# A change to a kernel

A Trainium2 kernel in Tile for eight cores. Each change is traced through the code before it is run; then its result is given, and at the end why.

## The inputs

From the reference program:

~~~python
kernel_name = 'mk_flamingo_gated_d1_seqx_r4_cf25af'
~~~

The reference program's inputs, by name, type and shape, before any split over the cores:

~~~text
x: bfloat16 [16, 512, 256]
ctx_512: bfloat16 [16, 1601, 128]
g_xattn: bfloat16 [1]
g_ffn: bfloat16 [1]
L0_xattn_Wk: bfloat16 [256, 256]
L0_xattn_bk: bfloat16 [256]
L0_xattn_Wq: bfloat16 [256, 256]
L0_xattn_bq: bfloat16 [256]
L0_xattn_Wv: bfloat16 [256, 256]
L0_xattn_bv: bfloat16 [256]
L0_xattn_Wck: bfloat16 [128, 256]
L0_xattn_bck: bfloat16 [256]
L0_xattn_Wcq: bfloat16 [256, 256]
L0_xattn_bcq: bfloat16 [256]
L0_xattn_Wcv: bfloat16 [128, 256]
L0_xattn_bcv: bfloat16 [256]
L0_xattn_Wp: bfloat16 [256, 256]
L0_xattn_bp: bfloat16 [256]
L0_ffn_Wg: bfloat16 [256, 32]
L0_ffn_W1: bfloat16 [32, 256, 128]
L0_ffn_W2: bfloat16 [32, 128, 256]
L0_ffn_W3: bfloat16 [32, 256, 128]
L0_ffn_Ws1: bfloat16 [256, 256]
L0_ffn_Ws2: bfloat16 [256, 256]
L0_ffn_Ws3: bfloat16 [256, 256]
~~~

## The kernel

This version passes the check below. Parts that the changes do not touch are left out, as marked.

~~~python
import concourse.bass as bass
import concourse.tile as tile
from concourse import mybir
from concourse.masks import make_identity
from concourse.kernels.custom_comms.mesh import tile_mesh_allgather_device
F32 = mybir.dt.float32
BF = mybir.dt.bfloat16
I32 = mybir.dt.int32
AF = mybir.ActivationFunctionType
OP = mybir.AluOpType
AX = mybir.AxisListType
PSUM = bass.MemoryType.PSUM
DRAM = bass.MemoryType.DRAM
ET = mybir.EngineType
T, D, NKC, CC, H, E, HID = 512, 256, 1601, 128, 16, 32, 128
NKT = 13
REM = NKC - 12 * 128
TINY = 2.0**-43
BLOCKS = [(0, 0, 256), (0, 256, 256), (1, 0, 256), (1, 256, 128), (1, 384, 128)]
GROUPS = [list(range(8))]
def input_shard_spec():
    return {}
class Unit:
    lag = [1.0]
    def __init__(self, gen, now):
        self.gen, self.done = gen, False
        self.now = now
        self.step(now)
    def step(self, now):
        try:
            r = next(self.gen)
            self.cost, self.ready, self.hold = r[0], now + r[1] * self.lag[0], len(r) > 2
        except StopIteration:
            self.done = True
class Metered:
    def __init__(self, eng):
        self.eng, self.ns = eng, 0.0
    def __getattr__(self, name):
        f = getattr(self.eng, name)
        def call(*args, **kw):
            n = 1
            for d in kw.get("out", args[0] if args else None).shape[1:]:
                n *= d
            self.ns += 130 + 0.85 * n
            return f(*args, **kw)
        return call
def careful(tc, ins, out):
    nc = tc.nc
    V, S, G, PE = nc.vector, nc.scalar, nc.gpsimd, nc.tensor
    CAP = 4 * 16 * T * 4 // E
    with (
        tc.tile_pool(name="f_c", bufs=1) as cp,
        tc.tile_pool(name="f_b", bufs=1) as bp,
        tc.tile_pool(name="f_w", bufs=2) as wk,
        tc.tile_pool(name="f_pS", bufs=1, space=PSUM) as pS,
        tc.tile_pool(name="f_pM", bufs=2, space=PSUM) as pM,
        tc.tile_pool(name="f_pA", bufs=1, space=PSUM) as pA,
    ):
        def ps(dt=F32):
            return pM.tile([128, 512] if dt == F32 else [128, 1024], dt, name="fm", tag="fm")[:]
        w = {}
        for nm in ("Wk", "Wq", "Wcq", "Wv", "Wck", "Wcv"):
            a = ins["L0_xattn_" + nm]
            w[nm] = cp.tile([128, a.shape[0] // 128, D], BF, name="f" + nm)
            nc.sync.dma_start(out=w[nm][:], in_=a.rearrange("(p c) f -> p c f", p=128))
        wp = cp.tile([128, 2, D], BF, name="fWp")
        nc.sync.dma_start(out=wp[:], in_=ins["L0_xattn_Wp"].rearrange("(c p) f -> p c f", p=128))
        wg = cp.tile([128, 2, E], BF, name="fWg")
        nc.sync.dma_start(out=wg[:], in_=ins["L0_ffn_Wg"].rearrange("(p c) e -> p c e", p=128))
        w1 = cp.tile([128, E + 2, 2, HID], BF, name="fw1")
        w3 = cp.tile([128, E + 2, 2, HID], BF, name="fw3")
        w2 = cp.tile([128, E + 2, D], BF, name="fw2")
# ... lines 73 to 80 left out
        rows = cp.tile([128, 7, D], BF, name="frows")
        for i, nm in enumerate(("bq", "bk", "bcq", "bck", "bv", "bcv", "bp")):
            nc.sync.dma_start(out=rows[:, i, :], in_=ins["L0_xattn_" + nm].rearrange("(o f) -> o f", o=1).broadcast_to([128, D]))
        gx = cp.tile([128, 2], BF, name="fgx")
        nc.sync.dma_start(out=gx[:, 0:1], in_=ins["g_xattn"].rearrange("(o f) -> o f", o=1).broadcast_to([128, 1]))
        nc.sync.dma_start(out=gx[:, 1:2], in_=ins["g_ffn"].rearrange("(o f) -> o f", o=1).broadcast_to([128, 1]))
        tg = cp.tile([128, 2], F32, name="ftg")
        S.activation(tg[:], gx[:], AF.Tanh)
        ident = cp.tile([128, 128], BF, name="fid")
        make_identity(nc, ident[:])
        ones = cp.tile([128, 128], BF, name="fones")
        V.memset(ones[:], 1.0)
        before = cp.tile([128, 128], BF, name="fbefore")
        V.memset(before[:], 1.0)
        G.affine_select(out=before[:], in_=before[:], pattern=[[1, 128]], compare_op=OP.is_gt, fill=0.0, base=0, channel_multiplier=-1)
        neg = cp.tile([128, 4, T], F32, name="fneg")
# ... lines 97 to 99 left out
        hr = cp.tile([128, 4, 2, 16], BF, name="fhr")
        V.memset(hr[:], 0.0)
        V.memset(hr[:, :, 0, :], 1.0)
        half = cp.tile([128, 2], F32, name="fhalf")
# ... lines 104 to 107 left out
        bias = cp.tile([128, 2, 4], F32, name="fbias")
# ... lines 109 to 113 left out
        bvs = cp.tile([128, D], F32, name="fbvs")
        V.tensor_tensor(bvs[:], rows[:, 4, :], rows[:, 5, :], op=OP.add)
        bpg = cp.tile([128, D], F32, name="fbpg")
        V.tensor_scalar(bpg[:], rows[:, 6, :], tg[:, 0:1], None, op0=OP.mult)
        eps = cp.tile([128, 1], F32, name="feps")
        V.memset(eps[:], 1e-5)
        run = cp.tile([128, E], F32, name="frun")
        V.memset(run[:], 0.0)
        def norm(dst, src):
            st = wk.tile([128, 6], F32, name="fst")
            mv = wk.tile([128, 2], F32, name="fmv")
            sd = wk.tile([128, 1], F32, name="fsd")
            V.bn_stats(st[:], src)
            V.bn_aggr(mv[:], st[:])
            S.activation(sd[:], mv[:, 1:2], AF.Sqrt, bias=eps[:])
            V.reciprocal(sd[:], sd[:])
            V.tensor_scalar(dst, src, mv[:, 0:1], sd[:], op0=OP.subtract, op1=OP.mult)
        with tc.For_i(0, 16, name="f_batch") as b:
            x = bp.tile([128, 4, D], BF, name="fx")
            nc.sync.dma_start(out=x[:], in_=ins["x"][bass.ds(b, 1)].rearrange("o (t p) d -> p (o t) d", p=128))
            cx = bp.tile([128, NKT, CC], BF, name="fcx")
# ... lines 135 to 138 left out
            xT = bp.tile([128, 2, T], BF, name="fxT")
            for t in range(4):
                xn = wk.tile([128, D], BF, name="fxn")
# ... lines 142 to 146 left out
            cT = bp.tile([128, NKT * 128], BF, name="fcT")
# ... lines 148 to 151 left out
            kT = bp.tile([128, 2, T], BF, name="fkT")
            qT = bp.tile([128, 2, 4, T], BF, name="fqT")
            kcT = bp.tile([128, 2, NKT * 128], BF, name="fkcT")
            vS = bp.tile([128, 4, D], BF, name="fvS")
            vC = bp.tile([128, NKT, D], BF, name="fvC")
            for g in range(2):
                gs = slice(g * 128, g * 128 + 128)
                for nm, bi in (("Wk", 1), ("Wq", 0), ("Wcq", 2)):
# ... lines 160 to 162 left out
                    if nm == "Wk":
                        V.tensor_scalar(kT[:, g, :], mt, bias[:, g, 1:2], None, op0=OP.add)
                    else:
                        for s in range(2):
                            V.tensor_scalar(qT[:, bi // 2, 2 * g + s, :], mt, bias[:, g, bi : bi + 1], half[:, s : s + 1], op0=OP.add, op1=OP.mult)
                for k0 in range(0, NKT, 4):
                    n = min(4, NKT - k0) * 128
                    mt = ps()
                    PE.matmul(mt[:, 0:n], w["Wck"][:, 0, gs], cT[:, k0 * 128 : k0 * 128 + n], start=True, stop=True)
                    V.tensor_scalar(kcT[:, g, k0 * 128 : k0 * 128 + n], mt[:, 0:n], bias[:, g, 3:4], None, op0=OP.add)
            for t in range(4):
                mt = ps()
# ... lines 175 to 181 left out
            with tc.For_i(0, 4, name="f_tile") as t:
                yb = wk.tile([128, D], F32, name="fyb")
                qt = wk.tile([128, 2, 4, 128], BF, name="fqt")
                for sc in range(2):
                    V.tensor_copy(qt[:, sc], qT[:, sc, :, bass.ds(t * 128, 128)])
                for hd in range(H):
# ... lines 188 to 190 left out
                    for sc, kk, vv, nk in ((0, kT, vS, T), (1, kcT, vC, NKC)):
                        sp = pS.tile([128, 2048], F32, name="fS")
# ... lines 193 to 196 left out
                        if sc == 0:
                            sm = wk.tile([128, T], F32, name="fsm")
                            V.tensor_tensor(sm[:], src, neg[:, bass.ds(t, 1), :].rearrange("p o k -> p (o k)"), op=OP.add)
                            src = sm[:]
                        mx = wk.tile([128, 2], F32, name="fmx")
                        V.tensor_reduce(mx[:, 0:1], src, axis=AX.X, op=OP.max)
                        V.tensor_scalar(mx[:, 0:1], mx[:, 0:1], -0.25, None, op0=OP.mult)
                        P = wk.tile([128, NKT * 128], BF, name="fP")
                        if sc:
# ... lines 206 to 209 left out
                        PT = wk.tile([128, NKT, 128], BF, name="fPT")
# ... lines 211 to 216 left out
                        y = pA.tile([128, 16], F32, name="fy")
# ... lines 218 to 220 left out
                yh = wk.tile([128, D], BF, name="fyh")
# ... lines 222 to 225 left out
                yT = wk.tile([128, 2, 128], BF, name="fyT")
# ... lines 227 to 230 left out
                x2 = wk.tile([128, D], F32, name="fx2")
                V.scalar_tensor_tensor(x2[:], mt[:, 0:D], tg[:, 0:1], bpg[:], op0=OP.mult, op1=OP.add)
                V.tensor_tensor(x2[:], x2[:], x[:, bass.ds(t, 1), :].rearrange("p o d -> p (o d)"), op=OP.add)
                xn = wk.tile([128, D], BF, name="fxn2")
# ... lines 235 to 238 left out
                xT2 = wk.tile([128, 2, 128], BF, name="fxT2")
# ... lines 240 to 243 left out
                lg = wk.tile([128, E], F32, name="flg")
                V.tensor_copy(lg[:], mt[:, 0:E])
                mx = wk.tile([128, 8], F32, name="fmx8")
                V.max(mx[:], lg[:])
                ng = wk.tile([128, 2], F32, name="fng")
                V.tensor_scalar(ng[:, 0:1], mx[:, 0:1], -1.0, None, op0=OP.mult)
                ex = wk.tile([128, E], F32, name="fex")
                S.activation(ex[:], lg[:], AF.Exp, bias=ng[:, 0:1], accum_out=ng[:, 1:2])
                V.reciprocal(ng[:, 1:2], ng[:, 1:2])
                V.tensor_copy(mx[:, 4:8], mx[:, 0:1].broadcast_to([128, 4]))
                rp = wk.tile([128, E], F32, name="frp")
                V.match_replace(rp[:], mx[:], lg[:], 3.0e38)
                mk = wk.tile([128, E], BF, name="fmk")
# ... lines 257 to 260 left out
                rr = wk.tile([128, E], F32, name="frr")
# ... lines 262 to 264 left out
                wv = wk.tile([128, E], F32, name="fwv")
                V.scalar_tensor_tensor(wv[:], ex[:], ng[:, 1:2], rr[:], op0=OP.mult, op1=OP.mult)
                ya = wk.tile([128, D], F32, name="fya")
                V.memset(ya[:], 0.0)
                for e in range(E + 2):
                    mt = ps()
# ... lines 271 to 273 left out
                    th = wk.tile([128, 128], F32, name="fth")
                    S.activation(th[:], mt[:, 0:128], AF.Tanh, scale=0.5)
                    u = wk.tile([128, 128], F32, name="fu")
                    V.scalar_tensor_tensor(u[:], th[:], 1.0, mt[:, 0:128], op0=OP.add, op1=OP.mult)
                    v = wk.tile([128, 128], BF, name="fv")
                    V.scalar_tensor_tensor(v[:], u[:], 0.5, mt[:, 128:256], op0=OP.mult, op1=OP.mult)
                    mo = ps()
                    PE.matmul(mo[:, 0:D], v[:], w2[:, e, :], start=True, stop=True)
                    V.scalar_tensor_tensor(ya[:], mo[:, 0:D], wv[:, e : e + 1] if e < E else 1.0, ya[:], op0=OP.mult, op1=OP.add)
                o = wk.tile([128, D], BF, name="fo")
                V.scalar_tensor_tensor(o[:], ya[:], tg[:, 1:2], x2[:], op0=OP.mult, op1=OP.add)
                nc.sync.dma_start(out=out[bass.ds(b, 1)].rearrange("o q d -> (o q) d")[bass.ds(t * 128, 128), :], in_=o[:])
def kernel(tc, ins, outs):
    with tc.tile_pool(name="flag", bufs=1) as fp:
        fine = fp.tile([1, 1], I32, name="fine")
        fast(tc, ins, outs, fine)
        ok = tc.nc.values_load(fine[0:1, 0:1], min_val=0, max_val=1)
        with tc.If(ok < 1):
            careful(tc, ins, outs[0])
def fast(tc, ins, outs, fine):
    nc = tc.nc
    V, S, G, PE = Metered(nc.vector), nc.scalar, nc.gpsimd, nc.tensor
# ... lines 296 to 298 left out
    with (
        tc.tile_pool(name="const", bufs=1) as cp,
        tc.tile_pool(name="work", bufs=2) as wk,
        tc.tile_pool(name="probs", bufs=6) as pp,
        tc.tile_pool(name="dram", bufs=5, space=DRAM) as dp,
        tc.tile_pool(name="psS", bufs=3, space=PSUM) as psS,
        tc.tile_pool(name="psA", bufs=1, space=PSUM) as psA,
        tc.tile_pool(name="psM", bufs=1, space=PSUM) as psM,
        tc.manual_schedule(engines={ET.PE, ET.Activation, ET.DVE}),
    ):
        wide = [True, 0]
        def misc(dt=F32):
            if wide[0]:
                wide[1] += 1
                if wide[1] % 3 or wide[0] == 2:
                    t = psS.tile([128, 1024] if dt == F32 else [128, 2048], dt, name="S", tag="S")
                    return t[:, 0 : 512 if dt == F32 else 1024]
            return psM.tile([128, 512] if dt == F32 else [128, 1024], dt, name="m", tag="m")[:]
        xt, cx = [], []
        for b in range(2):
            t = cp.tile([128, 4, D], BF, name=f"x{b}")
            xt.append(t)
            c = cp.tile([128, NKT, CC], BF, name=f"ctx{b}")
            V.memset(c[:, 12, :], 0.0)
            cx.append(c)
        def load_batch(b):
            src = ins["x"][bass.ds(pid * 2 + b, 1)].rearrange("o (t p) d -> p (o t) d", p=128)
            nc.sync.dma_start(out=xt[b][:, 0:2], in_=src[:, 0:2])
            nc.sync.dma_start(out=xt[b][:, 2:4], in_=src[:, 2:4])
            cs = ins["ctx_512"][bass.ds(pid * 2 + b, 1)]
            for k0, k1 in ((0, 4), (4, 12)):
                nc.sync.dma_start(out=cx[b][:, k0:k1, :], in_=cs[:, k0 * 128 : k1 * 128, :].rearrange("o (t p) d -> p (o t) d", p=128))
            nc.sync.dma_start(out=cx[b][0:REM, 12, :], in_=cs[:, 1536:NKC, :].rearrange("o p d -> p (o d)"))
        wraw = {}
        def load_w(nm, q):
            w = ins["L0_xattn_" + nm]
            t = cp.tile([128, w.shape[0] // 128, D], BF, name=nm + "r")
            q.dma_start(out=t[:], in_=w.rearrange("(p c) f -> p c f", p=128))
            wraw[nm] = t
        warm = cp.tile([128, 1], F32, name="warm")
        V.memset(warm[:], 0.0)
        S.activation(warm[:], warm[:], AF.Exp)
        brow = cp.tile([4, D], BF, name="brow")
        brow2 = cp.tile([2, D], BF, name="brow2")
        def load_b(i, nm, q):
            q.dma_start(out=(brow[i : i + 1, :] if i < 4 else brow2[i - 4 : i - 3, :]), in_=ins["L0_xattn_" + nm].rearrange("(o f) -> o f", o=1))
# ... lines 345 to 357 left out
        wp = cp.tile([128, 2, D], BF, name="wp")
        nc.sync.dma_start(out=wp[:], in_=ins["L0_xattn_Wp"].rearrange("(c p) f -> p c f", p=128))
        bpb = cp.tile([128, D], BF, name="bpb")
        nc.sync.dma_start(out=bpb[:], in_=ins["L0_xattn_bp"].rearrange("(o f) -> o f", o=1).broadcast_to([128, D]))
        gx = cp.tile([128, 2], BF, name="gx")
        nc.sync.dma_start(out=gx[:, 0:1], in_=ins["g_xattn"].rearrange("(o f) -> o f", o=1).broadcast_to([128, 1]))
        nc.sync.dma_start(out=gx[:, 1:2], in_=ins["g_ffn"].rearrange("(o f) -> o f", o=1).broadcast_to([128, 1]))
        wg = cp.tile([128, 2, E], BF, name="wg")
        nc.sync.dma_start(out=wg[:], in_=ins["L0_ffn_Wg"].rearrange("(p c) e -> p c e", p=128))
        load_batch(1)
        wall = cp.tile([128, E + 2, 3 * D], BF, name="wall")
# ... lines 369 to 379 left out
        ident = cp.tile([128, 128], BF, name="ident")
        make_identity(nc, ident[:])
        tri = cp.tile([128, 2, 128], BF, name="tri")
        G.memset(tri[:], 1.0)
        G.affine_select(out=tri[:], in_=tri[:], pattern=[[0, 2], [1, 128]], compare_op=OP.is_ge, fill=0.0, base=0, channel_multiplier=-1)
        tg = cp.tile([128, 2], F32, name="tg")
        bpg = cp.tile([128, D], F32, name="bpg")
        half = cp.tile([128, 2], F32, name="half")
        hr = cp.tile([128, 4, 2, 16], BF, name="hr")
# ... lines 389 to 394 left out
        halfb = cp.tile([128, 2], BF, name="halfb")
        V.tensor_copy(halfb[:], half[:])
        bias = cp.tile([128, 2, 6], F32, name="bias")
        bvs = cp.tile([128, 2], F32, name="bvs")
        mhalf = cp.tile([128, 4], F32, name="mhalf")
        G.memset(mhalf[:], -0.5)
        def make_bias():
            for g in range(2):
                mt = misc(BF)
                PE.transpose(mt[:, 0:4], brow[:, g * 128 : (g + 1) * 128], ident[0:4, 0:4])
                V.tensor_copy(bias[:, g, 0:4], mt[:, 0:4])
        def make_bvs():
            mt = misc(BF)
            for g in range(2):
                PE.transpose(mt[:, 2 * g : 2 * g + 2], brow2[:, g * 128 : (g + 1) * 128], ident[0:2, 0:2])
            V.tensor_copy(bias[:, :, 4:6], mt[:, 0:4].rearrange("p (g i) -> p g i", g=2))
            V.tensor_tensor(bvs[:], bias[:, :, 4], bias[:, :, 5], op=OP.add)
            V.tensor_scalar(bvs[:], bvs[:], 1.0 / TINY, None, op0=OP.mult)
        def ln_stats(src, mv, t):
            st = wk.tile([128, 6], F32, name="st", bufs=4)
            V.bn_stats(st[:], src)
            V.bn_aggr(mv[:, t, :], st[:])
        def rsqrt(mv, n, gap, newton=False):
            y = wk.tile([128, 4], F32, name="rsy")
            v = wk.tile([128, 4], F32, name="rsv")
            V.tensor_scalar(v[:, 0:n], mv[:, 0:n, 1], 1e-5, None, op0=OP.add)
            if newton:
                a = wk.tile([128, 4], F32, name="rsa")
# ... lines 423 to 433 left out
        def ln_apply(dst, src, mv, y, t):
            V.tensor_scalar(dst, src, mv[:, t, 0:1], y[:, t : t + 1], op0=OP.subtract, op1=OP.mult)
        kT, kcT, vS, vC, qT, qcT, vSf, vCf = {}, {}, {}, {}, {}, {}, {}, {}
        done = set()
        def project(b):
            mv = cp.tile([128, 4, 2], F32, name=f"mv{b}")
            xn = wk.tile([128, 4, D], BF, name="xna", bufs=1)
            xT = wk.tile([128, 2, T], BF, name="xT", bufs=1)
            kT[b] = cp.tile([128, 2, T], BF, name=f"kT{b}")
            qT[b] = cp.tile([128, 4, T], BF, name=f"qT{b}")
            qcT[b] = cp.tile([128, 4, T], BF, name=f"qcT{b}")
            kcT[b] = cp.tile([128, 2, NKT * 128], BF, name=f"kcT{b}")
            vSf[b] = cp.tile([128, 4 * H * 17 + 16], BF, name=f"vS{b}")
            vCf[b] = cp.tile([128, NKT * H * 17 + 16], BF, name=f"vC{b}")
# ... lines 448 to 455 left out
            def evac(X, dst, src, bi):
                if X is S:
                    S.activation(dst, src, AF.Identity, bias=bi)
                else:
                    X.tensor_scalar(dst, src, bi, None, op0=OP.add)
            def proj(nm, g, lo, hi):
                mt = misc()
                for c in range(2):
                    if c:
                        yield hi - lo, 0, 1
                    PE.matmul(mt[:, 0 : hi - lo], wraw[nm][:, c, g * 128 : (g + 1) * 128], xT[:, c, lo:hi], start=(c == 0), stop=(c == 1))
                return mt[:, 0 : hi - lo]
            def qp(dst, nm, bi, g, lo=0, hi=T):
                mt = yield from proj(nm, g, lo, hi)
                if b == 0:
                    for s_ in range(2):
                        V.tensor_scalar(dst[:, 2 * g + s_, lo:hi], mt, bias[:, g, bi : bi + 1], half[:, s_ : s_ + 1], op0=OP.add, op1=OP.mult)
                else:
                    q_ = wk.tile([128, T], BF, name="qraw", bufs=2)
                    V.tensor_scalar(q_[:, lo:hi], mt, bias[:, g, bi : bi + 1], None, op0=OP.add)
                    for s_ in range(2):
                        G.tensor_tensor(dst[:, 2 * g + s_, lo:hi], q_[:, lo:hi], halfb[:, s_ : s_ + 1].broadcast_to([128, hi - lo]), op=OP.mult)
                for t in range(lo, hi, 256):
                    done.add((nm, b, g, t // 256))
            def kp(g, lo=0, hi=T, X=V):
                mt = yield from proj("Wk", g, lo, hi)
                evac(X, kT[b][:, g, lo:hi], mt, bias[:, g, 1:2])
                for t in range(lo, hi, 256):
                    done.add(("Wk", b, g, t // 256))
            def vproj(t2):
                mt = misc()
                for t in range(2):
                    if t:
                        yield 512, 0, 1
                    for c in range(2):
                        PE.matmul(mt[:, t * 256 : t * 256 + 256], xT[:, c, (t2 * 2 + t) * 128 : (t2 * 2 + t + 1) * 128], wraw["Wv"][:, c, :], start=(c == 0), stop=(c == 1))
                V.tensor_copy(vS[b][:, t2 * 2 : t2 * 2 + 2, :, 0:16].rearrange("p t h d -> p (t h) d"), mt.rearrange("p (th d) -> p th d", d=16))
                done.add(("Wv", b, t2 * 2))
                done.add(("Wv", b, t2 * 2 + 1))
            ctxT = wk.tile([128, NKT * 128], BF, name="ctxT", bufs=1)
            def cT(k0, X=V):
                n = min(4, NKT - k0)
                mt = misc(BF)
                for k in range(n):
                    PE.transpose(mt[:, k * 128 : (k + 1) * 128], cx[b][:, k0 + k, :], ident[:])
                if X is S:
                    S.copy(ctxT[:, k0 * 128 : (k0 + n) * 128], mt[:, 0 : n * 128])
                else:
                    V.tensor_copy(ctxT[:, k0 * 128 : (k0 + n) * 128], mt[:, 0 : n * 128])
            def kc(g, k0):
                n = min(4, NKT - k0)
                mt = misc()
                PE.matmul(mt[:, 0 : n * 128], wraw["Wck"][:, 0, g * 128 : (g + 1) * 128], ctxT[:, k0 * 128 : (k0 + n) * 128], start=True, stop=True)
                evac(S if b == 0 and g == 0 and k0 <= 4 else V, kcT[b][:, g, k0 * 128 : (k0 + n) * 128], mt[:, 0 : n * 128], bias[:, g, 3:4])
                for k in range(k0, k0 + n):
                    done.add(("Wck", b, g, k))
            def vc(k0):
                n = min(2, NKT - k0)
                mt = misc()
                for k in range(n):
                    PE.matmul(mt[:, k * 256 : k * 256 + 256], ctxT[:, (k0 + k) * 128 : (k0 + k + 1) * 128], wraw["Wcv"][:, 0, :], start=True, stop=True)
                V.tensor_copy(vC[b][:, k0 : k0 + n, :, 0:16].rearrange("p t h d -> p (t h) d"), mt[:, 0 : n * 256].rearrange("p (th d) -> p th d", d=16))
                for k in range(k0, k0 + n):
                    done.add(("Wcv", b, k))
            def ctxpart():
                for k0 in range(0, NKT, 4):
                    yield 512, 0, 1
                    cT(k0)
                    yield 512, 700
                    kc(0, k0)
                    for k in range(k0, min(NKT, k0 + 4), 2):
                        yield 512, 700
                        vc(k)
            def norm(h, gap):
                tt = (2 * h, 2 * h + 1)
                for t in tt:
                    ln_stats(xt[b][:, t, :], mv, t)
                yield 0, 700
                mvh = mv[:, 2 * h : 2 * h + 2]
                y_ = yield from rsqrt(mvh, 2, gap)
                if b == 0 and h == 0:
                    cT(0, S)
                    cT(4, S)
                for t in tt:
                    ln_apply(xn[:, t, :], xt[b][:, t, :], mvh, y_, t - 2 * h)
            def xnT(h):
                mt = misc(BF)
                mv_ = mt[:, 0:512].rearrange("p (c t) -> p c t", c=2)
                for t in (2 * h, 2 * h + 1):
                    for c in range(2):
                        PE.transpose(mv_[:, c, (t - 2 * h) * 128 : (t - 2 * h + 1) * 128], xn[:, t, :].rearrange("p (d c) -> p c d", c=2)[:, c, :], ident[:])
                V.tensor_copy(xT[:, :, 256 * h : 256 * h + 256], mv_)
            def keys(g):
                for k0 in range(0, NKT, 4):
                    if g == 0 and not (b == 0 and k0 < 8):
                        yield 512, 0, 1
                        cT(k0)
                    yield 512, 700
                    kc(g, k0)
                    if g == 0:
                        for k in range(k0, min(NKT, k0 + 4), 2):
                            yield 512, 700
                            vc(k)
# ... lines 559 to 610 left out
        def add_unit(gen, prio=2):
            u = Unit(gen, now[0])
            u.prio = prio
            units.append(u)
            units.sort(key=lambda v: v.prio)
            return u
# ... lines 617 to 640 left out
        def need(key):
            u = proj_units[key[1]]
            while key not in done:
                for o in units:
                    while o.hold and not o.done and o is not u:
                        o.step(now[0])
                u.step(now[0])
                now[0] += 600
        steps, cur, w = [], [], 0
        for bi, (b, q0, Q) in enumerate(BLOCKS):
            for g in range(4):
                segs = [(0, kt, max(0, kt * 128 - q0)) for kt in range((q0 + Q) // 128)] + [(1, kt, 0) for kt in range(NKT)]
                for si, (sc, kt, lo) in enumerate(segs):
                    last = si == len(segs) - 1
                    while lo < Q:
                        n = min(Q - lo, 512 - w)
# ... lines 657 to 665 left out
        yqs = {}
        x2s = {}
        def normalise(bi, g, acc):
            b, q0, Q = BLOCKS[bi]
            n = Q // 128
            if g == 0:
                yqs[bi] = wk.tile([128, n, D], BF, name=f"yq{n}")
            rc = wk.tile([128, 2, 2, 4], F32, name="rc")
            V.reciprocal(rc[:, 0:n], acc[:, 0:n, :, :, 16])
            ty = wk.tile([128, 2, 2, 4, 16], F32, name="ty", bufs=1)
# ... lines 676 to 681 left out
        def emit_S(st):
            sp = [psS.tile([128, 1024], F32, name="S", tag="S")[:].rearrange("p (h q) -> p h q", h=2) for _ in range(2)]
# ... lines 684 to 694 left out
        def emit_exp(st, sp):
            W = st[-1][6] + st[-1][5]
            Ps = []
            for hp in range(2):
                P = pp.tile([128, 2, 512], BF, name="P")
                Ps.append(P)
                S.activation(P[:, :, 0:W], sp[hp][:, :, 0:W], AF.Exp, scale=0.25)
            for s in st:
                if s[7]:
                    for P in Ps:
                        (V if scattering else G).tensor_tensor(P[:, :, s[6] : s[6] + 128], P[:, :, s[6] : s[6] + 128], tri[:], op=OP.mult)
            return Ps
# ... lines 707 to 710 left out
        def emit_AV():
            while avq:
# ... lines 713 to 715 left out
                if first:
                    accs[0] = psA.tile([128, 2, 2, 4, 32], F32, name="acc")
# ... lines 718 to 724 left out
        mvall = cp.tile([128, 8, 2], F32, name="mvall")
        macc = cp.tile([128, E], F32, name="macc")
        G.memset(macc[:], 0.0)
        def post(bi):
# ... lines 729 to 731 left out
            xb = wk.tile([128, n, D], F32, name=f"xb{n}", bufs=1)
# ... lines 733 to 735 left out
            yT = wk.tile([128, 2, Q], BF, name=f"yT{n}", bufs=1)
# ... lines 737 to 740 left out
            for c in range(2):
                V.tensor_scalar(yT[:, c, :], mt[:, c * Q : (c + 1) * Q], bvs[:, c : c + 1], None, op0=OP.add)
            if bi == 0:
                V.tensor_scalar(wp[:], wp[:], TINY, None, op0=OP.mult)
            yield 512, 700
            x2 = cp.tile([128, n, D], F32, name=f"x2_{bi}")
            mt = misc()
            for t in range(n):
                if t:
                    yield 512, 0, 1
                for c in range(2):
                    PE.matmul(mt[:, t * D : (t + 1) * D], yT[:, c, t * 128 : (t + 1) * 128], wp[:, c, :], start=(c == 0), stop=(c == 1))
            V.scalar_tensor_tensor(x2[:], mt[:, 0 : n * D].rearrange("p (t d) -> p t d", d=D), tg[:, 0:1], xb[:], op0=OP.mult, op1=OP.add)
            yield 0, 1000
            mv = mvall[:, 2 * bi - (bi == 4) : 2 * bi - (bi == 4) + n]
            xn = wk.tile([128, n, D], BF, name=f"xnf{n}")
# ... lines 757 to 763 left out
            xT2 = cp.tile([128, 2, Q], BF, name=f"xT2_{bi}", tag="xT2" if n == 2 else f"xT2_{bi}")[:]
# ... lines 765 to 774 left out
            lg = wk.tile([128, n, E], F32, name=f"lg{n}")
            V.tensor_copy(lg[:], mt[:, 0 : n * E].rearrange("p (t e) -> p t e", e=E))
            mx = wk.tile([128, n, 8], F32, name=f"mx{n}")
            ng = wk.tile([128, n], F32, name=f"ng{n}")
            for t in range(n):
                V.max(mx[:, t, :], lg[:, t, :])
            late = wide[0] == 2
            V.tensor_scalar(ng[:], mx[:, :, 0], -0.5 if late else -1.0, None, op0=OP.mult)
            yield 0, 2000
            ex = wk.tile([128, n, E], F32, name=f"ex{n}")
            sm = wk.tile([128, n], F32, name=f"sm{n}")
            for t in range(n):
                if late:
                    S.activation(ex[:, t, :], lg[:, t, :], AF.Tanh, scale=0.5, bias=ng[:, t : t + 1])
                    dn = wk.tile([128, E], F32, name="rp")
# ... lines 790 to 794 left out
            wv = wk.tile([128, n, E], BF, name=f"wv{n}")
            rs = wk.tile([128, n], F32, name=f"rs{n}")
            V.reciprocal(rs[:], sm[:])
            yield 0, 600
            mk = wk.tile([128, n, E], BF, name=f"mk{n}")
            for t in range(n):
                yield 0, 300
                V.tensor_copy(mx[:, t, 4:8], mx[:, t, 0:1].broadcast_to([128, 4]))
                rp = wk.tile([128, E], F32, name="rp")
# ... lines 804 to 807 left out
            if n == 1:
                yield 128, 700 if bi < 4 else 2500
                wT = wk.tile([E, Q], BF, name="wT", bufs=1)
# ... lines 811 to 813 left out
                wd = dp.tile([E, Q], BF, name=f"wd{bi}", bufs=1)
# ... lines 815 to 817 left out
                if bi == 4:
                    yield 0, 2500
                x2s[bi] = (x2, xT2, wd)
                return
            x2s[bi] = (x2, xn, mk, wv)
            if bi == 1:
                add_unit(moe((0, 1)))
# ... lines 825 to 827 left out
            for s_ in range(2):
# ... lines 829 to 835 left out
                hs = wk.tile([128, 2, 2, 128], BF, name="hs", bufs=3)
                V.tensor_copy(hs[:].rearrange("p a b c -> p (a b c)"), hp)
                yield 0, 3000
                th = wk.tile([128, 256], BF, name="th", bufs=3)
# ... lines 840 to 842 left out
                u = wk.tile([128, 256], BF, name="u")
                V.scalar_tensor_tensor(u[:], th[:], 1.0, h1, op0=OP.add, op1=OP.mult)
                g_ = wk.tile([128, 256], BF, name="vsh")
# ... lines 846 to 849 left out
            for t in range(n):
                if t:
                    yield 512, 0, 1
                for s_ in range(2):
                    PE.matmul(ym[:, t * D : (t + 1) * D], gs[s_][:, t * 128 : (t + 1) * 128], w2[:, E + s_, :], start=(s_ == 0), stop=(s_ == 1))
            V.scalar_tensor_tensor(x2[:], ym.rearrange("p (t d) -> p t d", d=D), tg[:, 1:2], x2[:], op0=OP.mult, op1=OP.add)
        ones = cp.tile([128, 128], BF, name="ones")
        G.memset(ones[:], 1.0)
        before = cp.tile([128, 128], BF, name="before")
        G.memset(before[:], 1.0)
        G.affine_select(out=before[:], in_=before[:], pattern=[[1, 128]], compare_op=OP.is_gt, fill=0.0, base=0, channel_multiplier=-1)
        e64 = cp.tile([128, E], F32, name="e64")
        G.iota(e64[:], pattern=[[64, E]], base=1, channel_multiplier=0, allow_small_or_imprecise_dtypes=True)
        pio = cp.tile([128, 1], F32, name="pio")
        G.iota(pio[:], pattern=[[0, 1]], base=0, channel_multiplier=1, allow_small_or_imprecise_dtypes=True)
        zrow = cp.tile([128, D], BF, name="zrow")
        ones_e = cp.tile([128, E], F32, name="ones_e")
        G.memset(ones_e[:], 1.0)
        moe_dram = {}
        for si, rows in ((0, 4096), (2, 3072)):
            xs = dp.tile([rows, D], BF, name=f"xs{si}", bufs=1)
            ys = dp.tile([rows, D], BF, name=f"ys{si}", bufs=1)
            moe_dram[si] = (xs, ys, rows)
        gp = [cp.tile([128, 2, 2, 128], BF, name=f"gp{i}") for i in range(3)]
# ... lines 874 to 876 left out
        def moe(bis):
            xs, ys, rows = moe_dram[bis[0]]
            tiles = [(bi, t) for bi in bis for t in range(2)]
            nT = len(tiles)
            nch = rows // 128
            nov = (nch - 16) * 2
            yield 32 * 14, 2500
            rk = misc()
            for i, (bi, t) in enumerate(tiles):
                for k in range(i):
                    PE.matmul(rk[:, i * E : (i + 1) * E], ones[:], x2s[tiles[k][0]][2][:, tiles[k][1], :], start=(k == 0), stop=False)
                PE.matmul(rk[:, i * E : (i + 1) * E], before[:], x2s[bi][2][:, t, :], start=(i == 0), stop=True)
            for k in range(nT):
                PE.matmul(rk[:, nT * E : (nT + 1) * E], ones[:], x2s[tiles[k][0]][2][:, tiles[k][1], :], start=(k == 0), stop=(k == nT - 1))
            R = wk.tile([128, 4, E], F32, name="R", bufs=1)
            R = R[:, 0:nT]
            V.tensor_copy(R, rk[:, 0 : nT * E].rearrange("p (t e) -> p t e", e=E))
            yield 0, 500, 1
            ni = wk.tile([128, E], I32, name="ni", bufs=1)
            V.tensor_scalar(ni[:], rk[:, nT * E : (nT + 1) * E], 64.0, -1.0, op0=OP.max, op1=OP.add)
            V.tensor_scalar(ni[:], ni[:], 6, None, op0=OP.logical_shift_right)
            yield 0, 500
            nf = wk.tile([128, E], F32, name="nf", bufs=1)
            V.tensor_copy(nf[:], ni[:])
            inc = wk.tile([128, E], F32, name="inc", bufs=1)
            V.tensor_tensor_scan(inc[:], ones_e[:], nf[:], 0.0, OP.mult, OP.add)
            yield 0, 500
            df = wk.tile([128, E], F32, name="df", bufs=1)
# ... lines 905 to 908 left out
            sl = wk.tile([128, 4, E], F32, name="sl", bufs=1)
# ... lines 910 to 914 left out
            yield 0, 500
            for i, (bi, t) in enumerate(tiles):
                V.tensor_tensor(sl[:, i], sl[:, i], x2s[bi][2][:, t, :], op=OP.mult)
            yield 0, 500
            top = wk.tile([128, 4, 8], F32, name="top", bufs=1)
            for i in range(nT):
                V.max(top[:, i, :], sl[:, i])
            idx = wk.tile([128, 4, 4], I32, name="idx", bufs=2)
            V.tensor_scalar(idx[:, 0:nT], top[:, 0:nT, 0:4], -1.0, None, op0=OP.add)
            yield 0, 400
            oe = wk.tile([128, 1], F32, name="oe", bufs=2)
            oj = wk.tile([128, E], F32, name="oj", bufs=1)
            V.scalar_tensor_tensor(oj[:], inc[:], pio[:, 0:1], ones_e[:], op0=OP.is_le, op1=OP.mult, accum_out=oe[:])
            oei = wk.tile([128, 1], I32, name="oei", bufs=2)
            V.tensor_scalar(oei[:], oe[:], 31.0, None, op0=OP.min)
            sc = []
            scattering.append(1)
            for i, (bi, t) in enumerate(tiles):
                for k in range(4):
                    d = nc.gpsimd.indirect_dma_start(out=xs[:], out_offset=bass.IndirectOffsetOnAxis(ap=idx[:, i, k : k + 1], axis=0), in_=x2s[bi][1][:, t, :], in_offset=None)
                    if k % 2:
                        yield 0, 400
                    for o in sc:
                        tc.declare_no_dep(d.ins, o.ins, reason="distinct slots")
                    sc.append(d)
            yield 0, 700
            w4 = wk.tile([128, 4, 4], F32, name="w4", bufs=2)
            w4j = wk.tile([128, E], F32, name="w4j", bufs=1)
            for i, (bi, t) in enumerate(tiles):
                for k in range(4):
                    if k % 2 == 0:
                        yield 0, 400
                    V.scalar_tensor_tensor(w4j[:], sl[:, i], top[:, i, k : k + 1], x2s[bi][3][:, t, :], op0=OP.is_equal, op1=OP.mult, accum_out=w4[:, i, k : k + 1])
            while not mbuf.get("read", True):
                yield 0, 300
            mbuf["read"] = False
            if "xg" not in mbuf:
                two = [cp.tile([128, 10, D], BF, name=f"xw{i}", tag=tag) for i, tag in enumerate(("kcT0", "vC0"))]
                mbuf["xg"] = [t[:, 0:4, :] for t in two] + [cp.tile([128, 4, D], BF, name="xg2", tag="x0")[:]]
                mbuf["ow"] = [cp.tile([128, 2, 3, D], BF, name=f"ow{i}", tag=tag)[:] for i, tag in enumerate(("qT0", "qcT0"))]
                mbuf["ow"] += [t[:, 4:10, :].rearrange("p (i w) d -> p i w d", i=2) for t in two]
                mbuf["ow"] += [cp.tile([128, 2, 3, D], BF, name="ow4")[:], cp.tile([128, 2, 3, D], BF, name="ow5", tag="ctx1")[:]]
                mbuf["xT"] = [cp.tile([128, 2, 512], BF, name=f"xsT{i}", tag=tag) for i, tag in enumerate(("kT0", "vS0"))]
                mbuf["yg"] = [cp.tile([128, 4, D], BF, name="yg0", tag="ctx0"), wk.tile([128, 4, D], BF, name="yg1", tag="ctxT", bufs=1)]
                yb2 = wk.tile([128, 2, 2, D], BF, name="yb", tag="xna", bufs=1)
                mbuf["yb"] = [yb2[:, 0], yb2[:, 1]] + [cp.tile([128, 2, D], BF, name=f"yb{i}")[:] for i in range(2)]
                mbuf["n"] = 0
            xg, ow, xsT, yg, yb = (mbuf[k] for k in ("xg", "ow", "xT", "yg", "yb"))
            def reload(q):
                n4 = min(4, nch - q * 4)
                nc.sync.dma_start(out=xg[q % 3][:, 0:n4], in_=xs[q * 512 : q * 512 + n4 * 128].rearrange("(k p) d -> p k d", p=128))
            def overflow_weights(j):
                for i in range(2):
                    e = nc.sync.value_load(oei[2 * j + i : 2 * j + i + 1, 0:1], min_val=0, max_val=E - 1)
                    o = ow[j % len(ow)][:, i]
                    nc.sync.dma_start(out=o.rearrange("p w d -> p (w d)"), in_=wall[:, bass.ds(e, 1), :].rearrange("p o f -> p (o f)"))
            for q in range(3):
# ... lines 972 to 974 left out
            mbuf["busy"] = True
            for j in range(len(ow)):
                overflow_weights(j)
            yield 512, 14000 if nT == 4 else 2500
            scattering.clear()
            def wt(c, i):
                if c < 16:
                    e = 2 * c + i
                    return w1[:, e], w3[:, e], w2[:, e, :]
                o = ow[(c - 16) % len(ow)][:, i]
                return o[:, 0].rearrange("p (c h) -> p c h", c=2), o[:, 1].rearrange("p (c h) -> p c h", c=2), o[:, 2, :]
            ev = {}
# ... lines 987 to 989 left out
            def after(key, ns):
                while key not in ev or now[0] < ev[key] + ns * Unit.lag[0]:
                    yield 0, 100
# ... lines 993 to 1010 left out
            def stage_h():
                for p in range(npair):
# ... lines 1013 to 1029 left out
                    hs = wk.tile([128, 2, 2, 128], BF, name="hs", bufs=3)
# ... lines 1031 to 1038 left out
            def stage_g():
                for p in range(npair):
# ... lines 1041 to 1048 left out
                    else:
                        th = wk.tile([128, 2, 128], BF, name="th", bufs=3)
                        S.activation(th[:, 0:np_], hs[:, 0, 0:np_], AF.Tanh, scale=0.5)
                        yield 0, 1800
                        u = wk.tile([128, 2, 128], BF, name="u")
# ... lines 1054 to 1061 left out
            def stage_y():
                for p in range(npair):
# ... lines 1064 to 1068 left out
                    for k in range(np_):
                        if k:
                            yield 512, 0, 1
                        for i in range(2):
                            PE.matmul(ym[:, k * D : (k + 1) * D], gt[:, k, i, :], wt(2 * p + k, i)[2], start=(i == 0), stop=(i == 1))
                    yo = yb[p % len(yb)][:, 0:np_, :]
                    (S.copy if wide[0] == 2 else V.tensor_copy)(yo, ym[:, 0 : np_ * D].rearrange("p (k d) -> p k d", d=D))
                    nc.sync.dma_start(out=ys[2 * p * 128 : (2 * p + np_) * 128].rearrange("(k p) d -> p k d", p=128), in_=yo)
                    ev["y", p] = now[0]
                    for k in range(np_):
                        j = 2 * p + k - 16
                        if 0 <= j < nch - 16 - len(ow):
                            overflow_weights(j + len(ow))
            for st in (stage_y, stage_g, stage_h, stage_t):
                add_unit(st())
            yield from after(("y", npair - 1), 0)
            mbuf["busy"] = False
            while wide[0] != 2:
                yield 0, 500
            for i, (bi, t) in enumerate(tiles):
                o = yg[i % 2]
                for k in range(4):
                    nc.gpsimd.indirect_dma_start(out=o[:, k, :], out_offset=None, in_=ys[:], in_offset=bass.IndirectOffsetOnAxis(ap=idx[:, i, k : k + 1], axis=0))
                yield 0, 6000 if i == 0 else 2000
                ya = wk.tile([128, D], F32, name="ya", bufs=1)
                V.tensor_scalar(ya[:], o[:, 0, :], w4[:, i, 0:1], None, op0=OP.mult)
                for k in range(1, 4):
                    V.scalar_tensor_tensor(ya[:], o[:, k, :], w4[:, i, k : k + 1], ya[:], op0=OP.mult, op1=OP.add)
                yield 0, 700
                if i % 2 == 0:
                    snd = wk.tile([128, 2, D], BF, name="snd", bufs=2)
                result(snd, i % 2, (bi, t), ya[:])
                if i % 2:
                    send(snd, tiles[i - 1 : i + 1])
        def ffn(bi):
            _, xT2, wd = x2s[bi]
            yield 1536, 0
            wbs = {}
            for e0 in range(0, E, 16):
                if bi == 3:
                    wbs[e0] = cp.tile([128, 16, 128], BF, name=f"wb{e0}", tag=("qT1", "qcT1")[e0 // 16])
                else:
                    wbs[e0] = wk.tile([128, 16, 128], BF, name="wb", bufs=2)
                (S if bi == 4 else nc.sync).dma_start(out=wbs[e0][:], in_=wd[e0 : e0 + 16].rearrange("(o e) q -> o (e q)", o=1).broadcast_to([128, 16 * 128]))
            if bi == 3:
                y = psA.tile([128, D], F32, name="y", tag="acc")
            else:
                y = psM.tile([128, D], F32, name="y2", tag="m")
            pend = []
            cnt = [0]
            def second():
                e, ne, g_ = pend.pop(0)
                for i in range(ne):
                    cnt[0] += 1
                    PE.matmul(y[:], g_[:, i, :], w2[:, e + i, :], start=(cnt[0] == 1), stop=(cnt[0] == E + 2))
            for e, ne in [(E, 2)] + [(e, 4) for e in range(0, E, 4)]:
                yield 512 * ne, 0
                h = psS.tile([128, 1024], F32, name="S", tag="S")[:].rearrange("p (w i q) -> p w i q", w=2, i=4)
                for i in range(ne):
                    for k, w in enumerate((w1, w3)):
                        for c in range(2):
                            PE.matmul(h[:, k, i, :], w[:, e + i, c, :], xT2[:, c, :], start=(c == 0), stop=(c == 1))
                th = pp.tile([128, 4, 128], BF, name="P", tag="P")
                S.activation(th[:, 0:ne], h[:, 0, 0:ne], AF.Silu)
                h3 = pp.tile([128, 4, 128], BF, name="P", tag="P")
                S.activation(h3[:, 0:ne], h[:, 1, 0:ne], AF.Copy)
                gm = wk.tile([128, 4, 128], BF, name="gmx", bufs=4)
                if e < E:
                    v = wk.tile([128, 4, 128], BF, name="v")
                    V.tensor_tensor(v[:], th[:], h3[:], op=OP.mult)
                    V.tensor_tensor(gm[:], v[:], wbs[e // 16 * 16][:, e % 16 : e % 16 + 4, :], op=OP.mult)
                else:
                    V.tensor_tensor(gm[:, 0:ne], th[:, 0:ne], h3[:, 0:ne], op=OP.mult)
                pend.append((e, ne, gm))
                if len(pend) > 3:
                    yield 1024, 0
                    second()
            while pend:
                yield 1024, 0
                second()
            yield 0, 0
            snd = wk.tile([128, 2, D], BF, name="snd", bufs=2)
            result(snd, 0, (bi, 0), y[:])
            send(snd, [(bi, 0)], bi == 4)
        nsent = [0]
        outq = []
        def result(snd, i, tok, y):
            V.scalar_tensor_tensor(snd[:, i, :], y, tg[:, 1:2], x2s[tok[0]][0][:, tok[1], :], op0=OP.mult, op1=OP.add)
        def send(snd, toks, last=False):
            n = len(toks)
            rcv = cp.tile([128, 8 * 512], BF, name=f"rcv{nsent[0]}", tag=("kcT1", "vC1")[nsent[0] % 2])[:, 0 : 8 * n * D].rearrange("p (r f) -> p r f", r=8)
            nsent[0] += 1
            tile_mesh_allgather_device(tc, rcv, snd[:, 0:n].rearrange("p t d -> p (t d)"), "R p f -> S p R f", replica_groups=GROUPS)
            if last:
                flush_out(True)
            for i, (bi, t) in enumerate(toks):
                b, q0, Q = BLOCKS[bi]
                o = out.rearrange("(r b) q d -> b q r d", b=2)[b, q0 + t * 128 : q0 + (t + 1) * 128]
                if last:
                    nc.sync.dma_start(out=o, in_=rcv)
                else:
                    outq.append((now[0] + 6000, o, rcv[:, :, i * D : (i + 1) * D]))
        def flush_out(all_=False):
            while outq and (all_ or now[0] >= outq[0][0]):
                _, o, r = outq.pop(0)
                nc.sync.dma_start(out=o, in_=r)
        def verdict():
            ck = cp.tile([128, E + 1], BF, name="ck")
            fc = cp.tile([128, 8], F32, name="fc")
            V.tensor_copy(ck[:, 0:E], macc[:])
            V.tensor_scalar(fc[:], mvall[:, :, 1], 0.0, None, op0=OP.mult)
            fs = cp.tile([128, 1], F32, name="fs")
            V.tensor_reduce(fs[:], fc[:], axis=AX.X, op=OP.add)
            V.tensor_copy(ck[:, E : E + 1], fs[:])
            al = cp.tile([128, 8, E + 1], BF, name="al")
            tile_mesh_allgather_device(tc, al[:], ck[:], "R p f -> S p R f", replica_groups=GROUPS)
            yield
            sm = cp.tile([128, E + 1], BF, name="cks")
# ... lines 1187 to 1190 left out
            top = cp.tile([1, 2], F32, name="ckt")
            V.tensor_reduce(top[:, 0:1], mt[0:1, 0:E], axis=AX.X, op=OP.max)
            V.tensor_tensor(top[:, 1:2], top[:, 0:1], mt[0:1, E : E + 1], op=OP.add)
            V.tensor_scalar(fine[:], top[:, 1:2], 4.0 * 16 * T * 4 / E, None, op0=OP.is_le)
        proj_units[0] = Unit(project(0), 0.0)
        need(("Wq", 0, 0, 0))
        sp = emit_S(steps[0])
        Ps = emit_exp(steps[0], sp)
        S.activation(tg[:], gx[:], AF.Tanh)
        G.tensor_scalar(bpg[:], bpb[:], tg[:, 0:1], None, op0=OP.mult)
        proj_units[0].prio = 1
        units.append(proj_units[0])
        for i in range(len(steps)):
            prev = (steps[i], Ps)
            if i + 1 < len(steps):
                if any(BLOCKS[s[0]][0] == 1 for s in steps[i + 1]) and 1 not in proj_units:
                    proj_units[1] = add_unit(project(1), 1)
# ... lines 1208 to 1223 left out
            run_units(452)
            if i + 1 < len(steps):
                Ps = emit_exp(steps[i + 1], sp)
        while avq:
# ... lines 1228 to 1232 left out
        while True:
            if not started and 3 in x2s:
                started.append(add_unit(ffn(3), 3))
            if len(started) == 1 and 4 in x2s and started[0].done:
                started.append(add_unit(ffn(4), 3))
                vd = verdict()
                next(vd)
            if not units and len(started) == 2:
                break
            run_units(300)
# ... lines 1243 to 1247 left out
~~~

## The check

Each version is built for the chip and then run in the instruction-level simulator with its race detector on. The run must end, and the outputs must be finite and agree with the reference within bounds. A version can fail by a data race, a semaphore race, a deadlock, NaN or inf, wrong values, a read of memory that it has not written, or a refusal by the build. The simulator fills memory that was never written with NaN and refuses most reads of bytes that still belong to an earlier tile. Tile gives a tile its slot at its first write; tiles of one tag take their slots in the order in which the code first writes them, while other ready work may be reordered; a deadlock over slots is found when the kernel is built.

## Change 1, to the kernel above

~~~diff
--- before.py
+++ after.py
@@ -945,6 +945,7 @@
                     if k % 2 == 0:
                         yield 0, 400
                     V.scalar_tensor_tensor(w4j[:], sl[:, i], top[:, i, k : k + 1], x2s[bi][3][:, t, :], op0=OP.is_equal, op1=OP.mult, accum_out=w4[:, i, k : k + 1])
+            V.tensor_scalar(w4[:], w4[:], tg[:, 1:2], None, op0=OP.mult)
             while not mbuf.get("read", True):
                 yield 0, 300
             mbuf["read"] = False
@@ -1090,14 +1091,11 @@
                 for k in range(4):
                     nc.gpsimd.indirect_dma_start(out=o[:, k, :], out_offset=None, in_=ys[:], in_offset=bass.IndirectOffsetOnAxis(ap=idx[:, i, k : k + 1], axis=0))
                 yield 0, 6000 if i == 0 else 2000
-                ya = wk.tile([128, D], F32, name="ya", bufs=1)
-                V.tensor_scalar(ya[:], o[:, 0, :], w4[:, i, 0:1], None, op0=OP.mult)
-                for k in range(1, 4):
-                    V.scalar_tensor_tensor(ya[:], o[:, k, :], w4[:, i, k : k + 1], ya[:], op0=OP.mult, op1=OP.add)
-                yield 0, 700
                 if i % 2 == 0:
                     snd = wk.tile([128, 2, D], BF, name="snd", bufs=2)
-                result(snd, i % 2, (bi, t), ya[:])
+                ya = wk.tile([128, D], F32, name="ya", bufs=1)
+                for k in range(4):
+                    V.scalar_tensor_tensor(snd[:, i % 2, :] if k == 3 else ya[:], o[:, k, :], w4[:, i, k : k + 1], ya[:] if k else x2s[bi][0][:, t, :], op0=OP.mult, op1=OP.add)
                 if i % 2:
                     send(snd, tiles[i - 1 : i + 1])
         def ffn(bi):
~~~

### Trace

1. The diff, in order.
 - Hunk 1 adds one vector op in `moe`, after the loop that fills `w4`: `V.tensor_scalar(w4[:], w4[:], tg[:, 1:2], None, op0=OP.mult)`. It touches the full tile `w4` [128, 4, 4] F32 (tag `w4`, 2 slots) and column 1 of `tg`.
 - Hunk 2, at the end of `moe`, drops the first multiply, the three accumulations, a `yield 0, 700` and the call of `result`. It adds a four-trip loop that starts from `x2s[bi][0][:, t, :]`, keeps the partial sum in `ya` (tag `ya`, 1 slot) and writes `snd[:, i % 2, :]` (tag `snd`, 2 slots) on the last trip.
 - No PSUM bank, DRAM index, pool or explicit semaphore changes.

2. Arithmetic of hunk 2. Before: `ya` = Σ o_k·w_k, then `result` gave ya·tg + x2. After, with w'_k = w_k·tg: k=0 gives ya = o_0·w'_0 + x2; k=1 and k=2 add to `ya`; k=3 writes snd = o_3·w'_3 + ya. The sum is the same apart from rounding. The partial sum stays F32, and only the last write is BF, as `result` wrote it. Values agree.

3. Operands. On trip k=0, i=0, `in0` is [128, 256] BF from `o`, the scalar is [128, 1] F32 from `w4`, and `in1` is [128, 256] F32 from `x2`. On k=3 the output is [128, 256] BF in SBUF. All start at partition 0, so the different-quadrant hazard of the Trainium skill's VectorE page does not arise. `tg` is F32 [128, 1] as a pointer scalar. Legal.

4. Order and slots of hunk 2. Is `x2` complete when it is read at k=0? The shared-expert line `V.scalar_tensor_tensor(x2[:], ym..., tg[:, 1:2], x2[:], ...)` is in `post`; `moe` reads `x2` only after `while wide[0] != 2`, and the old `result` call read it there too, one 700 ns yield later. Dependencies on the tile are tracked for whichever order is emitted; the lines that set `wide[0]` to 2 are left out. `ya` has one slot: its last reader is the k=3 op on the same engine, so tile i+1 can take it afterwards. `snd` is first written at k=3 of the even tile and sent after the odd one. No cycle forms.

5. `tg` for hunk 1. `S.activation(tg[:], gx[:], AF.Tanh)` is emitted before the step loop that runs the units, so column 1 is written before any `moe` reads it.

6. Who writes `w4`? The loop is `for i, (bi, t) in enumerate(tiles): for k in range(4):` with `accum_out=w4[:, i, k : k + 1]`, so only rows i < nT are written. For `moe((0, 1))`, `tiles` holds (0,0), (0,1), (1,0), (1,1): nT = 4, i = 0..3, 16 columns, the whole tile. The added op reads 16 written columns. This call closes.

7. Is there a call with fewer tiles? `moe_dram` is built from `((0, 4096), (2, 3072))` and `moe` indexes it by `bis[0]`, so a second call starts at block 2. Blocks 3 and 4 have Q = 128, n = 1, and leave `post` through the `if n == 1` branch to `ffn`, storing a three-element entry without `mk` and `wv`. The second call is therefore `(2,)`: nT = 2. The line that adds it falls in 825 to 827, left out, but `14000 if nT == 4 else 2500` also allows for a second size.

8. That call by hand: tiles (2,0), (2,1). Writes go to `w4[:, 0, 0..3]` and `w4[:, 1, 0..3]`, 8 columns of 16. `w4[:, 2:4, :]`, 32 bytes per partition, is written by nothing under this tile: no memset, and no other printed line writes `w4`. The added op reads `w4[:]`, all 16 columns.

9. Could the earlier call's data cover those columns? The tile is a new one with `bufs=2`. In the second slot the 8 columns were never written and hold the fill. In the first slot they would still belong to the earlier tile. Both are reads of unwritten tile bytes. The neighbouring ops are cut to the used rows: `R[:, 0:nT]`, `idx[:, 0:nT]`, `top[:, 0:nT, 0:4]`. The products in rows 2 and 3 are never used by the final loop, so the outputs would be finite, but the read itself happens on every schedule.

10. Weighing. Hunk 2 holds in value, order and slots. Hunk 1 reads half of a tile that the two-tile call never writes, certain once that call reaches the line. The forecast is a refused read of unwritten memory; a NaN report for the same bytes is the nearest alternative.

Verdict before the run: it reads memory that it has not written, or goes out of bounds (chance of passing: 7 in 100).

### Result

The version read memory that it had not written, or went out of bounds.

~~~text
concourse.bass_interp.WorkerFailure: Worker process crashed during simulation: 1 (exit code 1), 2 (exit code 1), 3 (exit code 1), 4 (exit code 1), 5 (exit code 1), 6 (exit code 1), 7 (exit code 1), 8 (exit code 1)
Worker 1 raised RuntimeError: Attempt to read data for sbuf tensor w4_5183 (id: 470) accessed memory that's partially uninitialized
(The other workers' errors are in this exception's `raised`, and on stderr.)
~~~

## Trying a fix

Steps 8 and 9 found this fault: the message's tensor `w4_5183`, "partially uninitialized", is the `w4` of the two-tile call, whose rows 2 and 3 the added `V.tensor_scalar(w4[:], w4[:], ...)` reads unwritten. A repair has to limit that op to the `nT` rows written.

~~~diff
--- before.py
+++ after.py
@@ -946,5 +946,5 @@
                         yield 0, 400
                     V.scalar_tensor_tensor(w4j[:], sl[:, i], top[:, i, k : k + 1], x2s[bi][3][:, t, :], op0=OP.is_equal, op1=OP.mult, accum_out=w4[:, i, k : k + 1])
-            V.tensor_scalar(w4[:], w4[:], tg[:, 1:2], None, op0=OP.mult)
+            V.tensor_scalar(w4[:, 0:nT], w4[:, 0:nT], tg[:, 1:2], None, op0=OP.mult)
             while not mbuf.get("read", True):
                 yield 0, 300
~~~

With `0:nT` the op covers 16 columns in the four-tile call and 8 in the two-tile call, exactly those that `accum_out` filled. The final loop reads the same rows. The risk left is a second fault hidden by the first: the shortened tail of `moe` drops a yield and so shifts the order of units, and `x2` is now read at k=0. Both look sound, so a pass is likely. Chance of passing: 90 in 100.

The patched version passed the check.

The run confirms that cutting the added multiply to `0:nT` removes the refused read, and that hunks 1 and 2 pass together in the simulator; the patched version was not run on a chip. The patch cures the fault and gives up no part of the change. Neither hunk was tested alone. The patched line differs from the first only where `nT` is below 4, so the two runs together show that a smaller call exists; that it is the two-tile call of block 2 is inferred from the printed lines, since the line that adds it is left out. No other printed place shows the slip.

## Why change 1 failed

The rule is that a vector operation may not read bytes of a tile that nothing has written under that tile; it comes from the check. Before the change, the final loop alone read `w4`, by single columns with `i` below the tile count, so the unwritten rows did not matter.

On a chip (not run) the code settles it as harmless: the product is per element, and the final loop reads only `w4[:, i, k : k + 1]` with i below the tile count, so stale rows 2 and 3 never reach an output. Only the checker objects.

The trace in hindsight. Step 8 decided it. Step 9 left open which of the two slots the two-tile call's `w4` takes; the message speaks of uninitialized memory, so the second-slot account, bytes never written, is the one that fits, and the first-slot case is not what was reported. Step 7 leaned on left-out lines 825 to 827 for the second call; `moe_dram`, `BLOCKS` and the `nT == 4` test carry the inference, and the result supports it. Step 4 noted that the lines setting `wide[0]` to 2 are left out; the patched version keeps hunk 2 unchanged, so its order, slots and values passed the simulator.

To carry over. When an added whole-tile operation reads a tile filled by a loop over a variable number of tiles, compare the slice it reads with what the smallest call writes, and see whether neighbouring operations are cut to that count.
